# A change to a kernel

A Trainium2 kernel in Tile for eight cores. Each change is traced through the code before it is run; then its result is given, and at the end why.

## The inputs

From the reference program:

~~~python
kernel_name = 'mk_sandwich_d2_jaxref_r8_72d48a'
~~~

The reference program's inputs, by name, type and shape, before any split over the cores:

~~~text
L0_attn_x: bfloat16 [8, 512, 128]
L0_attn_ln1_w: bfloat16 [6, 128]
L0_attn_ln1_b: bfloat16 [6, 128]
L0_attn_wq: bfloat16 [6, 128, 128]
L0_attn_wk: bfloat16 [6, 128, 128]
L0_attn_wv: bfloat16 [6, 128, 128]
L0_attn_wo: bfloat16 [6, 128, 128]
L0_attn_bo: bfloat16 [6, 128]
L0_attn_ln2_w: bfloat16 [6, 128]
L0_attn_ln2_b: bfloat16 [6, 128]
L0_attn_w1: bfloat16 [6, 128, 512]
L0_attn_w2: bfloat16 [6, 512, 128]
L0_ffn_W_fc: bfloat16 [512, 128]
L0_ffn_W_proj: bfloat16 [128, 512]
L1_attn_Win: bfloat16 [128, 128]
L1_attn_bin_: bfloat16 [128]
L1_attn_A_log: bfloat16 [128, 64]
L1_attn_B: bfloat16 [128, 64]
L1_attn_C: bfloat16 [128, 64]
L1_attn_Dp: bfloat16 [128]
L1_attn_dt: bfloat16 [128]
L1_attn_Wout: bfloat16 [128, 128]
L1_attn_bout: bfloat16 [128]
L1_ffn_W_r: bfloat16 [128, 128]
L1_ffn_W_k: bfloat16 [128, 128]
L1_ffn_W_v: bfloat16 [128, 128]
L1_ffn_mu_r: bfloat16 [128]
L1_ffn_mu_k: bfloat16 [128]
~~~

## The kernel

This version passes the check below.

~~~python
import math
import numpy as np
import ml_dtypes
import concourse.bass as bass
import concourse.tile as tile
from concourse import mybir
F = mybir.ActivationFunctionType
A = mybir.AluOpType
AX = mybir.AxisListType
BF = mybir.dt.bfloat16
F32 = mybir.dt.float32
F32R = mybir.dt.float32r
DEPTH = 6
FILLS4 = (4, 2, 0, 4, 0)
FILLS0 = (6, 3, 4, 0, 12)
TF = (4, 3)
FILLS = (4, 2, 0, 4, 0)
NLIM, QLIM = 70.0, 12.0
GROUP = [list(range(8))]
SH = ("core_a", "core_b", "hbm")
def input_shard_spec():
    return {
        "L0_attn_x": (SH, None, None),
        "L1_attn_A_log": (SH, None),
        "L1_attn_B": (SH, None),
        "L1_attn_C": (SH, None),
        "L1_attn_Dp": (SH,),
        "L1_attn_dt": (SH,),
    }
def _spike_thresholds():
    def count(y):
        m, c = 0.0, 0
        for _ in range(5):
            m = 0.9 * m + y - (1.0 if m > 1.0 else 0.0)
            c += m > 1.0
        return c
    th = []
    for k in range(1, 6):
        lo, hi = 0.0, 4.0
        for _ in range(80):
            mid = 0.5 * (lo + hi)
            lo, hi = (lo, mid) if count(mid) >= k else (mid, hi)
        th.append(hi)
    return th
def _consts():
    bf = ml_dtypes.bfloat16
    eye = np.eye(128, dtype=np.float32)
    cen = eye - 1.0 / 128
    blk = np.kron(np.eye(8), np.ones((16, 16))).astype(np.float32)
    small = np.concatenate([eye, cen, blk, 0.5 * cen, np.kron(np.eye(8), np.ones((16, 1)))], axis=1).astype(bf)
    p = np.arange(128)
    f = np.arange(512)
    l = 4 * p[:, None] + np.arange(4)[None, :]
    th = 2 * np.pi * (f + 0.25) / 512
    ang = l[:, :, None] * th[None, None, :]
    fwd = np.stack([np.cos(ang), np.sin(ang)], axis=1).reshape(128, 2 * 4 * 512).astype(bf)
    fp = (np.arange(4)[None, :] * 128 + p[:, None])
    lc = 4 * (np.arange(512) % 128) + np.arange(512) // 128
    ang2 = (2 * np.pi * (fp + 0.25) / 512)[:, :, None] * lc[None, None, :]
    inv = (np.stack([np.cos(ang2), np.sin(ang2)], axis=1) / 512).reshape(128, 2 * 4 * 512).astype(bf)
    return small, fwd, inv
def kernel(tc, ins, outs):
    nc = tc.nc
    small_np, fwd_np, inv_np = _consts()
    small_d = nc.inline_tensor(small_np, name="c_small")
    fwd_d = nc.inline_tensor(fwd_np, name="c_fwd")
    inv_d = nc.inline_tensor(inv_np, name="c_inv")
    TH = _spike_thresholds()
    H2 = range(2)
    with (
        tc.sbuf_pool(name="cst", bufs=1) as cst,
        tc.sbuf_pool(name="wrk", bufs=2) as wrk,
        tc.psum_pool(name="ps", bufs=1) as ps,
        nc.allow_low_precision(reason="bf16 branches"),
        nc.allow_non_contiguous_dma("weights"),
    ):
        V, S, G, T = nc.vector, nc.scalar, nc.gpsimd, nc.tensor
        def mm(out, lhsT, rhs, start=True, stop=True, **k):
            return T.matmul(out, lhsT, rhs, start=start, stop=stop, skip_group_check=True, **k)
        def bank(name, dt=F32, w=512):
            return ps.tile([128, w], dt, name=name, tag="w", bufs=5)
        def bgbank(name, dt=F32, w=512):
            return ps.tile([128, w], dt, name=name, tag="bg", bufs=1)
        def flat(ap):
            return ap.rearrange("p a b -> p (a b)")
        S.preload_act_table_set("natural_log_exp_and_others")
        def D(out, in_):
            nc.sync.dma_start(out=out, in_=in_)
        def D3(out, in_):
            nc.gpsimd.dma_start(out=out, in_=in_)
        x0 = cst.tile([128, 4, 128], BF, name="x0")
        small = cst.tile([128, 520], BF, name="small")
        I, C, BLK, CH, HB = small[:, 0:128], small[:, 128:256], small[:, 256:384], small[:, 384:512], small[:, 512:520]
        rowsA = cst.tile([12, 128], BF, name="rowsA")
        rowsB = cst.tile([18, 128], BF, name="rowsB")
        rowsC = cst.tile([3, 128], BF, name="rowsC")
        wqkv = cst.tile([128, 6, 3, 128], BF, name="wqkv")
        wo2 = cst.tile([128, 6, 5, 128], BF, name="wo2")
        w1 = cst.tile([128, 6, 512], BF, name="w1")
        L = lambda n: ins["L0_attn_" + n]
        D(x0[:], ins["L0_attn_x"][0].rearrange("(p t) c -> p t c", t=4))
        D(small[:], small_d[:, :])
        D3(rowsA[0:6, :], L("ln1_w")[:, :])
        D3(rowsA[6:12, :], L("ln1_b")[:, :])
        for j, n in enumerate(("wq", "wk", "wv")):
            D(wqkv[:, 0, j, :], L(n)[0])
        D3(rowsB[0:6, :], L("ln2_w")[:, :])
        D3(rowsB[6:12, :], L("ln2_b")[:, :])
        D3(rowsB[12:18, :], L("bo")[:, :])
        D(w1[:, 0, :], L("w1")[0])
        D(wo2[:, 0, 0, :], L("wo")[0])
        D(wo2[:, 0, 1:5, :], L("w2")[0].rearrange("(b f) c -> f b c", b=4))
        for j, n in enumerate(("wq", "wk", "wv")):
            D(wqkv[:, 1:6, j, :], L(n)[1:6].rearrange("i p c -> p i c"))
        D(w1[:, 1:6, :], L("w1")[1:6].rearrange("i p c -> p i c"))
        D(wo2[:, 1:6, 0, :], L("wo")[1:6].rearrange("i p c -> p i c"))
        for i in range(1, DEPTH):
            D(wo2[:, i, 1:5, :], L("w2")[i].rearrange("(b f) c -> f b c", b=4))
        ssm = cst.tile([8, 3, 2, 64], BF, name="ssm")
        dtt = cst.tile([8, 2], BF, name="dtt")
        dpr = cst.tile([1, 16], BF, name="dpr")
        binr = cst.tile([1, 128], BF, name="binr")
        for k, n in enumerate(("A_log", "B", "C")):
            D3(ssm[:, k], ins["L1_attn_" + n].rearrange("(h d) n -> d h n", h=2))
        D3(dtt[:], ins["L1_attn_dt"][:].rearrange("(h d) -> d h", h=2))
        D(dpr[:], ins["L1_attn_Dp"][:].unsqueeze(0))
        D(binr[:], ins["L1_attn_bin_"][:].unsqueeze(0))
        for k, n in enumerate(("L1_attn_bout", "L1_ffn_mu_r", "L1_ffn_mu_k")):
            D(rowsC[k:k + 1, :], ins[n][:].unsqueeze(0))
        fcw = cst.tile([128, 4, 128], BF, name="fcw")
        D(fcw[:], ins["L0_ffn_W_fc"].rearrange("(b f) c -> f b c", b=4))
        pjw = cst.tile([128, 512], BF, name="pjw")
        D(pjw[:], ins["L0_ffn_W_proj"][:, :])
        sq5 = cst.tile([128, 5, 128], BF, name="sq5")
        for k, n in enumerate(("L1_attn_Win", "L1_attn_Wout", "L1_ffn_W_r", "L1_ffn_W_k", "L1_ffn_W_v")):
            D(sq5[:, k], ins[n][:, :])
        fwd = cst.tile([128, 2, 4, 512], BF, name="fwd")
        D(fwd[:].rearrange("p a b c -> p (a b c)"), fwd_d[:, :])
        inv = cst.tile([128, 2, 4, 512], BF, name="inv")
        D(inv[:].rearrange("p a b c -> p (a b c)"), inv_d[:, :])
        def const(name, v, dt=F32, w=1):
            t = cst.tile([128, w], dt, name=name)
            V.memset(t[:], v)
            return t
        oc = const("oc", 1.0 / 128, BF)
        o1 = const("o1", 1.0, BF, 128)
        nth = cst.tile([128, 5], F32, name="nth")
        for k in range(5):
            V.memset(nth[:, k:k + 1], -float(TH[k]))
        If = cst.tile([128, 128], F32, name="If")
        bqs = cst.tile([128, 6, 2], F32, name="bqs")
        bs = cst.tile([128, 4, 6], F32, name="bs")
        mv = cst.tile([128, 4, 2], F32, name="mv")
        lv0 = cst.tile([128, 4], F32, name="lv0")
        rs0 = cst.tile([128, 4], F32, name="rs0")
        h0 = cst.tile([128, 4, 128], F32R, name="h0")
        Ir = cst.tile([128, 128], F32R, name="Ir")
        Z = [ps.tile([128, 512], F32, name=f"Z{h}", tag="Z", bufs=2) for h in H2]
        def input_ln():
            for h in H2:
                sl = slice(2 * h, 2 * h + 2)
                for t in (2 * h, 2 * h + 1):
                    V.bn_stats(bs[:, t, :], x0[:, t, :])
                for t in (2 * h, 2 * h + 1):
                    V.bn_aggr(mv[:, t, :], bs[:, t, :])
                S.activation(lv0[:, sl], mv[:, sl, 1], F.Ln, bias=1e-5)
                S.activation(rs0[:, sl], lv0[:, sl], F.Exp, scale=-0.5)
            V.tensor_copy(Ir[:], I)
            for t in range(4):
                V.tensor_scalar(h0[:, t, :], x0[:, t, :], mv[:, t, 0:1], rs0[:, t:t + 1], op0=A.subtract, op1=A.mult)
        def enter():
            for h in H2:
                for t in range(2):
                    mm(Z[h][:, t * 128:t * 128 + 128], h0[:, 2 * h + t, :], Ir[:], start=t == 0)
        ZA = [z[:, 0:256] for z in Z]
        def columns(rows, n, name):
            v = cst.tile([128, n], F32, name=name)
            b = cst.tile([128, n], BF, name=name + "b")
            box = []
            def pe():
                box.append(bank(name + "_p", BF, 1024))
                T.transpose(box[0][:, 0:n], rows[:], I[0:n, 0:n])
            def dve():
                V.tensor_copy(v[:], box[0][:, 0:n])
                V.tensor_copy(b[:], box[0][:, 0:n])
            return v, b, pe, dve
        vA, vAb, vA_pe, vA_dve = columns(rowsA, 12, "vA")
        vB, vBb, vB_pe, vB_dve = columns(rowsB, 18, "vB")
        vC, vCb, vC_pe, vC_dve = columns(rowsC, 3, "vC")
        last = [None]
        def table(name):
            ld = S.preload_act_table_set(name)
            tc.add_manual_dep(ld.ins, last[0].ins.name, mybir.DependencyInfo(mybir.DependencyClass.NoSync, mybir.DependencyReason.DATA))
        def fill(n):
            if n:
                spare = bank("spare")
                for _ in range(n):
                    mm(spare[:, 0:128], I, C)
        def lns(srcs, cb=None, outs_=(None, None), fine=False, e=1e-5, slot=lambda n: None, fills=(0, 0), lead=0, mid=0, after=None):
            cp, sq, r, lv, rs, res = [], [], [], [], [], []
            for h in H2:
                sq.append(wrk.tile([128, 256], BF, name="sq", tag=f"sq{h}"))
                S.activation(sq[h][:], srcs[h], F.Square, bias=0.0 if cb is None else cb)
            slot("c")
            for h in H2:
                cp.append(wrk.tile([128, 256], F32 if fine else BF, name="cp", tag=f"cp{h}{fine}"))
                if cb is None:
                    V.tensor_copy(cp[h][:], srcs[h])
                else:
                    V.tensor_scalar(cp[h][:], srcs[h], cb, None, op0=A.add)
            for h in H2:
                r.append(bank("lnr"))
                for _ in range(0 if h else lead):
                    mm(r[0][:, 0:128], I, C)
                for t in range(2):
                    mm(r[h][:, 256 + t:257 + t], sq[h][:, t * 128:t * 128 + 128], oc[:])
                if h == 0:
                    slot("p")
                    slot("d")
                    fill(mid)
            if not slot("q"):
                fill(fills[0])
            for h in H2:
                lv.append(wrk.tile([128, 2], F32, name="lv", tag=f"lv{h}"))
                S.activation(lv[h][:], r[h][:, 256:258], F.Ln, bias=e)
                rs.append(wrk.tile([128, 2], F32R if fine else BF, name="rs", tag=f"rs{h}{fine}"))
                last[0] = S.activation(rs[h][:], lv[h][:], F.Exp, scale=-0.5)
            slot("a")
            for h in H2:
                for t in range(2):
                    mm(r[h][:, t * 128:t * 128 + 128], rs[h][:, t:t + 1].to_broadcast([128, 128]), Ir[:] if fine else I)
            if not slot("b") and not after:
                fill(fills[1])
            if after:
                after()
            for h in H2:
                o = outs_[h]
                if o is None:
                    o = wrk.tile([128, 256], F32R if fine else BF, name="xn", tag=f"xn{h}{fine}")[:]
                a, b = cp[h][:], r[h][:, 0:256]
                if len(o.shape) == 3:
                    a, b = (v.rearrange("p (a b) -> p a b", a=2) for v in (a, b))
                V.tensor_tensor(o, a, b, op=A.mult)
                res.append(o)
            return res
        P = [{} for _ in range(DEPTH)]
        def row_sums(i):
            P[i]["sm"] = wrk.tile([128, 5], F32, name="sm")
            V.tensor_reduce(P[i]["sm"][:], wo2[:, i], axis=AX.X, op=A.add)
        def prep_pool(i):
            if i:
                prep_wf(i)
                prep_w1(i)
            prep_wo(i)
            if not i:
                prep_w1(i)
        def prep_w1(i):
            w1f = P[i]["w1f"] = cst.tile([128, 512], BF, name=f"w1f{i}")
            G.tensor_scalar(w1f[:], w1[:, i], vB[:, i:i + 1], 0.99, op0=A.mult, op1=A.mult)
        def prep_wo(i):
            d = P[i]
            woc = cst.tile([128, 5, 128], BF, name=f"woc{i}")
            smm = wrk.tile([128, 5], F32, name="smm")
            if "sm" in d:
                G.tensor_scalar(smm[:], d.pop("sm")[:], 1.0 / 128, 1.0, op0=A.mult, op1=A.mult)
            else:
                tr = wrk.tile([128, 5, 128], F32, name="tr")
                src, k, at = wo2[:, i], 64, 0
                while k >= 1:
                    dst = tr[:, :, at:at + k]
                    G.tensor_tensor(dst, src[:, :, 0:k], src[:, :, k:2 * k], op=A.add)
                    src, at, k = dst, at + k, k // 2
                G.tensor_scalar(smm[:].unsqueeze(2), src, 1.0 / 128, 1.0, op0=A.mult, op1=A.mult)
            G.tensor_tensor(woc[:], wo2[:, i], smm[:].unsqueeze(2).to_broadcast([128, 5, 128]), op=A.subtract)
            d["woc"] = woc
        def prep_wf(i):
            wf = cst.tile([128, 3, 128], BF, name=f"wf{i}")
            (V if i == 0 else G).tensor_scalar(flat(wf[:]), flat(wqkv[:, i]), vA[:, i:i + 1], 1.0, op0=A.mult, op1=A.mult)
            P[i]["wf"] = wf
        def u1a(i):
            pb = P[i]["pb"] = bank("pq")
            for k, w in enumerate((0, 2)):
                mm(pb[:, k:k + 1], wqkv[:, i, w, :], vAb[:, 6 + i:7 + i], start=k == 0)
        def u1b(i):
            if "pb" not in P[i]:
                P[i]["pb"] = bank("pq")
            pb = P[i]["pb"]
            for b in range(4):
                mm(pb[:, 2 + b:3 + b], w1[:, i, b * 128:b * 128 + 128], vBb[:, 6 + i:7 + i], start=i == 0 and b == 0)
        def u1(i):
            u1a(i)
            u1b(i)
        def u2a(i):
            V.tensor_copy(bqs[:, i], P[i]["pb"][:, 0:2])
            if i == 0:
                P[i].pop("pb")
        def u2b(i):
            pb = P[i].pop("pb")
            b1 = cst.tile([128, 4], F32, name=f"b1{i}")
            V.tensor_scalar(b1[:], pb[:, 2:6], 0.99, None, op0=A.mult)
            bb = cst.tile([128, 5], BF, name=f"bb{i}")
            V.tensor_copy(bb[:, 0:1], bqs[:, i, 1:2])
            V.tensor_copy(bb[:, 1:5], pb[:, 2:6])
            P[i].update(b1=b1, bb=bb)
        def u2(i):
            u2a(i)
            u2b(i)
        def u3(i):
            pl, bb, woc = P["bg"], P[i]["bb"], P[i]["woc"]
            mm(pl[:, 256:257], woc[:, 0, :], bb[:, 0:1], start=False)
            mm(pl[:, 256:257], C, vBb[:, 12 + i:13 + i], start=False)
            for b in range(4):
                mm(pl[:, 257:258], woc[:, 1 + b, :], bb[:, 1 + b:2 + b], start=False)
        def u4(i):
            pl = P["bg"]
            P[i]["ca"] = cst.tile([128, 1], BF if i else F32, name=f"ca{i}")
            P[i]["cf"] = cst.tile([128, 1], BF, name=f"cf{i}")
            V.tensor_copy(P[i]["ca"][:], pl[:, 256:257])
        def u4b(i):
            pl, d = P["bg"], P[i]
            if i:
                V.tensor_scalar(d["cf"][:], pl[:, 257:258], 0.01, None, op0=A.mult)
            else:
                V.scalar_tensor_tensor(d["cf"][:], pl[:, 257:258], 0.01, d["ca"][:], op0=A.mult, op1=A.add)
        def shift(c):
            for h in H2:
                mm(ZA[h], I, c[:, 0:1].to_broadcast([128, 256]), start=False)
        def u5(i):
            pt = P[i]["pt"] = bgbank("pt", BF, 1024)
            for b in range(4):
                T.transpose(pt[:, b * 128:b * 128 + 128], w1[:, i, b * 128:b * 128 + 128], I)
        def u6(i):
            w1t = P[i]["w1t"] = cst.tile([128, 512], BF, name=f"w1t{i}")
            S.activation(w1t[:], P[i].pop("pt")[:, 0:512], F.Copy)
        def u7(i):
            for b in range(4):
                mm(P["bg"][:, 0:128], P[i]["w1t"][:, b * 128:b * 128 + 128], P[i]["woc"][:, 1 + b, :], start=b == 0)
        def u8(i):
            lin = P[i]["lin"] = cst.tile([128, 128], BF, name=f"lin{i}")
            V.tensor_scalar(lin[:], P["bg"][:, 0:128], vB[:, i:i + 1], 0.01, op0=A.mult, op1=A.mult)
        P = dict(enumerate(P))
        vs = [cst.tile([128, 2, 128], BF, name=f"vs{h}") for h in H2]
        plan = {}
        def layer(i, safe=False, fills=FILLS):
            def at(where):
                def go(eng=""):
                    fs = () if safe else plan.pop((i, where + eng), ())
                    for f in fs:
                        f()
                    return len(fs)
                return go
            d = P[i]
            wf = d["wf"]
            xs = lns(ZA, None, slot=at("ln1"), fills=fills, lead=2 if i else 0)
            if safe:
                km = wrk.tile([128, 3], F32, name="km")
                for h in H2:
                    kT = bank("kT")
                    mm(kT[:, 0:256], wf[:, 1, :], xs[h])
                    V.tensor_reduce(km[:, h:h + 1], kT[:, 0:256], axis=AX.X, op=A.max, negate=True)
                V.tensor_tensor(km[:, 2:3], km[:, 0:1], km[:, 1:2], op=A.min)
                dk = wrk.tile([128, 128], BF, name="dk")
                V.tensor_scalar(dk[:], I, km[:, 2:3], None, op0=A.mult)
                dq = wrk.tile([128, 128], BF, name="dq")
                V.tensor_scalar(dq[:], I, bqs[:, i, 0:1], None, op0=A.mult)
            kq, vp, ek, eq = [], [], [], []
            for h in H2:
                kq.append(bank("kq"))
                vp.append(bank("vp"))
                eq.append(wrk.tile([128, 256], BF, name="eq", tag=f"eq{h}"))
                ek.append(wrk.tile([128, 256], BF, name="ek", tag=f"ek{h}"))
                q, x = kq[h], xs[h]
                mm(q[:, 256:512], wf[:, 0, :], x)
                for t in range(2):
                    mm(q[:, t * 128:t * 128 + 128], x[:, t * 128:t * 128 + 128], wf[:, 1, :], start=False)
                    if safe:
                        mm(q[:, t * 128:t * 128 + 128], o1[:], dk[:], start=False)
                if safe:
                    qt = bank("qt")
                    for t in range(2):
                        mm(qt[:, t * 128:t * 128 + 128], x[:, t * 128:t * 128 + 128], wf[:, 0, :], start=t == 0)
                        mm(qt[:, t * 128:t * 128 + 128], o1[:], dq[:], start=False)
                    nm = wrk.tile([128, 16], F32, name="nm")
                    V.tensor_reduce(nm[:], qt[:, 0:256].rearrange("p (a b) -> p a b", b=16), axis=AX.X, op=A.max, negate=True)
                    nme = wrk.tile([128, 16, 16], BF, name="nme")
                    V.tensor_copy(nme[:], nm[:].unsqueeze(2).to_broadcast([128, 16, 16]))
                    for t in range(2):
                        mm(q[:, 256 + t * 128:384 + t * 128], flat(nme[:, 8 * t:8 * t + 8, :]), I, start=False)
                for t in range(2):
                    mm(vp[h][:, t * 128:t * 128 + 128], x[:, t * 128:t * 128 + 128], wf[:, 2, :], start=t == 0)
            at("mid")("d")
            for h in H2:
                S.activation(eq[h][:], kq[h][:, 256:512], F.Exp, bias=bqs[:, i, 0:1])
                V.tensor_copy(flat(vs[h][:]), vp[h][:, 0:256])
            for h in H2:
                S.activation(ek[h][:], kq[h][:, 0:256], F.Exp)
            def sums(h):
                for t in range(2):
                    mm(vp[h][:, 256 + 8 * t:264 + 8 * t], eq[h][:, t * 128:t * 128 + 128], HB, start=t == 0)
            def spread(h):
                for t in range(2):
                    mm(vp[h][:, t * 128:t * 128 + 128], flat(x_[h][:, 8 * t:8 * t + 8, :]), I, start=False)
            cx = bank("cx")
            def context(h):
                for t in range(2):
                    mm(cx[:, 0:128], vs[h][:, t, :], ek[h][:, t * 128:t * 128 + 128], start=h == 0 and t == 0)
                for t in range(2):
                    mm(cx[:, 128:129], ek[h][:, t * 128:t * 128 + 128], o1[:, 0:1], start=False)
            fill(fills[4])
            sums(0)
            at("mid")("p")
            sums(1)
            at("mid")("q")
            context(0)
            context(1)
            x_, r_ = [], []
            for h in H2:
                r_.append(wrk.tile([128, 16], F32, name="rq", tag=f"rq{h}"))
                V.reciprocal(r_[h][:], vp[h][:, 256:272])
            for h in H2:
                x_.append(wrk.tile([128, 16, 16], BF, name="rse", tag=f"rse{h}"))
            V.tensor_copy(x_[0][:], r_[0][:].unsqueeze(2).to_broadcast([128, 16, 16]))
            S.activation(x_[1][:], r_[1][:].unsqueeze(2).to_broadcast([128, 16, 16]), F.Copy)
            at("post")("d")
            cm = wrk.tile([128, 128], BF, name="cm")
            V.tensor_tensor(cm[:], cx[:, 0:128], BLK, op=A.mult)
            rk = wrk.tile([128, 1], F32, name="rk")
            V.reciprocal(rk[:], cx[:, 128:129])
            at("post")("e")
            spread(0)
            spread(1)
            fill(fills[2])
            mm(cx[:, 256:384], cm[:], d["woc"][:, 0, :], start=False)
            if not at("z")():
                fill(fills[3])
            if i:
                shift(d["ca"])
            M = wrk.tile([128, 128], BF, name="M")
            S.activation(M[:], cx[:, 256:384], F.Copy, scale=rk[:, 0:1])
            for h in H2:
                n_ = wrk.tile([128, 256], BF, name="qn", tag=f"qn{h}")
                V.tensor_tensor(n_[:], eq[h][:], vp[h][:, 0:256], op=A.mult)
                mm(ZA[h], M[:], n_[:], start=False)
            at("late")("d")
            xs = lns(ZA, None if i else d["ca"][:, 0:1], slot=at("ln2"), fills=fills, after=lambda: shift(d["cf"]), lead=6)
            hss = [[], []]
            def hidden(h, b):
                hp = bank("hp")
                mm(hp[:, 0:256], d["w1f"][:, b * 128:b * 128 + 128], xs[h])
                hs = wrk.tile([128, 256], BF, name="hs", tag=f"hs{h}", bufs=4)
                if b % 2:
                    V.tensor_scalar(hs[:], hp[:, 0:256], d["b1"][:, b:b + 1], 0.0, op0=A.add, op1=A.max)
                else:
                    S.activation(hs[:], hp[:, 0:256], F.Relu, bias=d["b1"][:, b:b + 1])
                hss[h].append(hs)
            def back(h, bs):
                for b in bs:
                    mm(ZA[h], d["woc"][:, 1 + b, :], hss[h][b][:], start=False)
            for b in range(4):
                hidden(0, b)
            hidden(1, 0)
            hidden(1, 1)
            hidden(1, 2)
            mm(ZA[0], d["lin"][:], xs[0], start=False)
            hidden(1, 3)
            back(0, range(4))
            mm(ZA[1], d["lin"][:], xs[1], start=False)
            back(1, range(4))
            at("end")("p")
            at("end")("e")
            at("end")("g")
            at("end")("d")
        R = {}
        def flip(src, n, name, dt=BF):
            def pe():
                p = R[name + "p"] = bank(name + "_p", BF, 1024)
                for k in range(n):
                    T.transpose(p[:, k * 128:k * 128 + 128], src(k), I)
            def act():
                o = R[name] = cst.tile([128, n * 128], dt, name=name)
                S.activation(o[:], R.pop(name + "p")[:, 0:n * 128], F.Copy)
            return pe, act
        def out_pe():
            p = R["po"] = bank("po")
            mm(p[:, 0:128], sq5[:, 1, :], C)
            mm(p[:, 128:129], C, vCb[:, 0:1], start=False)
            mm(p[:, 256:384], o1[0:1, :], binr[:], start=False)
        def out_act():
            p = R.pop("po")
            for name, sl, w, dt in (("woutT", slice(0, 128), 128, BF), ("boutc", slice(128, 129), 1, BF), ("binb", slice(256, 384), 128, BF)):
                R[name] = cst.tile([128, w], dt, name=name)
                S.activation(R[name][:], p[:, sl], F.Copy)
        def mix_pool():
            R["mixes"] = []
            for k, at in ((1, 1), (2, 2)):
                wt = R["s4"][:, at * 128:at * 128 + 128]
                a = cst.tile([128, 128], BF, name=f"mixa{k}")
                G.tensor_scalar(a[:], wt, vC[:, k:k + 1], 1.0, op0=A.mult, op1=A.mult)
                om = cst.tile([128, 1], F32, name=f"om{k}")
                G.tensor_scalar(om[:], vC[:, k:k + 1], -1.0, 1.0, op0=A.mult, op1=A.add)
                b = cst.tile([128, 128], BF, name=f"mixb{k}")
                G.tensor_scalar(b[:], wt, om[:, 0:1], 1.0, op0=A.mult, op1=A.mult)
                R["mixes"].append((a, b))
        def k0_pool():
            io = R["io"] = cst.tile([128, 128], F32, name="io")
            G.iota(io[:], [[4, 128]], base=0, channel_multiplier=0, allow_small_or_imprecise_dtypes=True)
            R["wq4"] = cst.tile([128, 8, 2, 4], F32R, name="wq4")
            G.tensor_scalar(R["wq4"][:].rearrange("p a b c -> p (a b c)"), io[:, 0:64], 0.0, 1.0, op0=A.mult, op1=A.mult)
            R["pwe"] = cst.tile([128, 8, 128], F32R, name="pwe")
        def k1_act():
            a1 = R["a1"] = cst.tile([8, 2, 64], F32, name="a1")
            S.activation(a1[:], ssm[:, 0], F.Exp, scale=-1.0)
            dtb = dtt[:].unsqueeze(2).to_broadcast([8, 2, 64])
            ld = R["ld"] = cst.tile([8, 2, 2, 64], F32, name="ld")
            cb = cst.tile([8, 2, 64], F32, name="cb")
            G.tensor_tensor(cb[:], ssm[:, 1], ssm[:, 2], op=A.mult)
            G.tensor_tensor(ld[:, 1], cb[:], dtb, op=A.mult)
            G.tensor_tensor(ld[:, 0], a1[:], dtb, op=A.mult)
        def k2_pe():
            p = R["ltp"] = bank("lt_p")
            for k in range(2):
                T.transpose(p[:, 8 * k:8 * k + 8], R["ld"][:, k].rearrange("d h n -> d (h n)"), If[0:8, 0:8])
            mm(p[:, 16:32], o1[0:1, :], dpr[:], start=False)
        def k3_dve():
            lt = R["lt"] = cst.tile([128, 32], F32, name="lt")
            p = R.pop("ltp")
            V.tensor_copy(lt[:], p[:, 0:32])
            R["lneg"] = cst.tile([128, 8], F32, name="lneg")
            V.tensor_scalar(R["lneg"][:], p[:, 0:8], -1.0, None, op0=A.mult)
        def k4_act(ks):
            def go():
                for k in ks:
                    S.activation(R["pwe"][:, k], R["io"][:], F.Exp, scale=R["lneg"][:, k:k + 1])
            return go
        def k5_act():
            eq4 = cst.tile([128, 4, 8], F32, name="eq4")
            for q in range(4):
                S.activation(eq4[:, q, :], R["lt"][:, 0:8], F.Exp, scale=-float(q))
            for hh in range(2):
                sl = slice(64 * hh, 64 * hh + 64)
                for q in range(4):
                    G.tensor_tensor(R["wq4"][sl, :, hh, q], eq4[sl, q, :], R["lt"][sl, 8:16], op=A.mult)
        kk = cst.tile([128, 4, 16], BF, name="kk")
        def k6_pe(dds):
            for dd in dds:
                mm(P["bg"][:, 384 + dd * 8:392 + dd * 8], R["pwe"][:, dd, :], R["wq4"][:, dd].rearrange("p a b -> p (a b)"), start=False)
        def k7_dve(d0):
            V.tensor_copy(kk[:].rearrange("p q (h d) -> p d h q", h=2)[:, d0:d0 + 4], P["bg"][:, 384 + 8 * d0:416 + 8 * d0].rearrange("p (d h q) -> p d h q", h=2, q=4))
        kmine = cst.tile([128, 128], BF, name="kmine")
        def k8_pe(cs):
            def go():
                p = R["kfp"] = bank("kf_p")
                for fb in range(4):
                    for q in range(4):
                        mm(p[:, fb * 16:fb * 16 + 16], fwd[:, cs, q, fb * 128:fb * 128 + 128], kk[:, q, :], start=q == 0)
            return go
        def k9_dve(cs):
            def go():
                p = R.pop("kfp")
                if cs:
                    V.tensor_copy(kmine[:, 64:128], p[:, 0:64])
                else:
                    dp = R["lt"][:, 16:32].unsqueeze(1).to_broadcast([128, 4, 16])
                    V.tensor_tensor(kmine[:, 0:64].rearrange("p (a b) -> p a b", a=4), p[:, 0:64].rearrange("p (a b) -> p a b", a=4), dp, op=A.add)
            return go
        kall = cst.tile([128, 8, 128], BF, name="kall")
        def kshare():
            with tc.collective(replica_groups=GROUP, shared_outs=[kall[:]], sems=1) as cc:
                (rk_,) = cc.sems
                n_ = cc.remote_dma_broadcast_einops(kall[:], kmine[:], remote_sem=rk_, repeat="R p f -> S p R f")
                cc.wait_inc(rk_, n_, acquire=[kall[:]])
        g4 = cst.tile([128, 4], F32, name="g4")
        gi = cst.tile([1, 1], mybir.dt.int32, name="gi")
        def g1_pool():
            R["sqw"] = cst.tile([128, 6, 256], BF, name="sqw")
            for i in range(DEPTH):
                w = flat(P[i]["wf"][:])[:, 0:256]
                G.tensor_tensor(R["sqw"][:, i], w, w, op=A.mult)
            gb = R["gb"] = cst.tile([128, 6], F32, name="gb")
            G.tensor_tensor(gb[:], bqs[:, :, 0], bqs[:, :, 0], op=A.mult)
            G.tensor_scalar(gb[:], gb[:], 1.0 / QLIM**2, 1.0, op0=A.mult, op1=A.mult)
        def g2_pe():
            p = R["gp"] = bank("gp")
            for i in range(DEPTH):
                for k in range(2):
                    mm(p[:, 2 * i + k:2 * i + k + 1], R["sqw"][:, i, k * 128:k * 128 + 128], o1[:, 0:1], start=i == 0 and k == 0)
        def g3_dve():
            V.tensor_reduce(g4[:, 0:1], R["gb"][:], axis=AX.X, op=A.max)
            V.tensor_reduce(g4[:, 1:2], R.pop("gp")[:, 0:12], axis=AX.X, op=A.max)
            V.scalar_tensor_tensor(g4[:, 3:4], g4[:, 1:2], 128.0 / NLIM**2, g4[:, 0:1], op0=A.mult, op1=A.max)
        def g4_pe():
            T.transpose(P["bg"][0:1, 384:512], g4[:, 3:4], If[:])
        def g5_dve():
            g1 = cst.tile([1, 1], F32, name="g1")
            V.tensor_reduce(g1[:], P["bg"][0:1, 384:512], axis=AX.X, op=A.max)
            V.tensor_scalar(gi[:], g1[:], 1.0, None, op0=A.is_gt)
        def branch_on():
            R["unsafe"] = nc.values_load(gi[0:1, 0:1], min_val=0, max_val=1)
        def bg():
            P["bg"] = bgbank("pl")
        def go(i, where, *fs):
            plan.setdefault((i, where), []).extend(fs)
        U = lambda f, i: (lambda: f(i))
        for j in range(DEPTH):
            if j + 1 < DEPTH:
                go(j, "ln1p" if j else "endp", U(u1, j + 1))
                go(*((j, "midd") if j else (1, "ln1c")), U(u2, j + 1))
                go(j, "endp", U(u5, j + 1))
            go(j, "ln1a", U(u6, j))
            go(j, "midp" if j else "z", bg, U(u7, j))
            go(j, "midq" if j else "z", U(u3, j))
            go(j, "postd" if j else "lated", U(u4, j))
            go(j, "poste" if j else "lated", U(u4b, j))
            go(j, "ln2d", U(u8, j))
        go(0, "ln1q", U(u1b, 0), U(u5, 0))
        go(0, "midd", U(row_sums, 0), U(prep_pool, 0), U(u2b, 0))
        go(0, "ln2d", U(prep_wf, 1), U(prep_w1, 1))
        go(0, "ende", U(row_sums, 1), U(prep_wo, 1))
        go(0, "endg", U(prep_pool, 2), U(prep_pool, 3), U(prep_pool, 4), U(prep_pool, 5))
        go(1, "midp", vC_pe)
        go(1, "ln2d", vC_dve)
        fl = [flip(lambda t: x0[:, t, :], 4, "x0T"), flip(lambda k: fcw[:, k, :], 4, "fcT", F32R),
              flip(lambda k: pjw[:, k * 128:k * 128 + 128], 4, "pjT", F32R), flip(lambda k: sq5[:, (0, 2, 3, 4)[k], :], 4, "s4")]
        for j, (pe, act) in enumerate(fl):
            go(j + 1, "ln2p", pe)
            go(j + 1, "ln2a", act)
        go(4, "ln2a", mix_pool)
        go(5, "ln2p", out_pe)
        go(5, "ln2a", out_act)
        go(0, "ln2a", k1_act)
        go(1, "ln1p", k2_pe)
        go(1, "midd", k3_dve)
        go(2, "ln1a", k4_act((0, 1)))
        go(2, "ln2a", k5_act)
        go(3, "ln1a", k4_act((2, 3)))
        go(4, "ln1a", k4_act((4, 5)))
        go(3, "ln2a", k4_act((6, 7)))
        go(3, "z", lambda: k6_pe((0, 1)))
        go(3, "ln2q", lambda: k6_pe((2, 3)))
        go(4, "z", lambda: k6_pe((4, 5)))
        go(4, "ln2q", lambda: k6_pe((6, 7)))
        go(3, "endd", lambda: k7_dve(0))
        go(4, "endd", lambda: k7_dve(4))
        go(5, "ln1q", k8_pe(0))
        go(5, "lated", k9_dve(0))
        go(4, "midd", g1_pool)
        go(4, "endp", g2_pe)
        go(5, "ln1d", g3_dve)
        go(5, "z", g4_pe, lambda: fill(2))
        go(5, "lated", g5_dve)
        go(5, "endp", branch_on)
        go(5, "ln2q", k8_pe(1))
        go(5, "endd", k9_dve(1), kshare)
        ENG = mybir.EngineType
        with tc.manual_schedule(engines={ENG.PE, ENG.Activation, ENG.DVE, ENG.Pool}):
            G.tensor_copy(If[:], I)
            k0_pool()
            ahead = bank("ahead")
            for _ in range(36):
                mm(ahead[:, 0:128], o1[:], o1[:])
            vA_pe()
            input_ln()
            vA_dve()
            enter()
            vB_pe()
            u1a(0)
            prep_wf(0)
            u2a(0)
            vB_dve()
            layer(0, fills=FILLS0)
            for i in range(1, DEPTH):
                layer(i, fills=FILLS4 if i == 4 else FILLS)
        assert not plan, plan
        kept = {(k, h): cst.tile([128, 256], F32R if k == 1 else BF, name=f"t{k}_{h}") for k in (1, 2, 3) for h in H2}
        mine = [cst.tile([128, 256], BF, name=f"mine{h}") for h in H2]
        def keep(k, h):
            return kept[k, h][:]
        KRR = cst.tile([128, 4, 2, 128], BF, name="KRR")
        KII = cst.tile([128, 4, 2, 128], BF, name="KII")
        def rest():
            with tc.manual_schedule(engines={ENG.PE, ENG.Activation, ENG.DVE, ENG.Pool}):
                tail()
        def tail():
            x0T, fcT, pjT, woutT, boutc, binb = (R[n] for n in ("x0T", "fcT", "pjT", "woutT", "boutc", "binb"))
            winT, wvT, mixes = R["s4"][:, 0:128], R["s4"][:, 384:512], R["mixes"]
            kv = kall[:].rearrange("p r (s d) -> p s r d", s=8)
            XA = [Z[h][:, 256:512] for h in H2]
            fo = bgbank("fo")
            def fold(h, tk, start=False, eye=I):
                for t in range(2):
                    dst = fo[:, (1 - h) * 256 + t * 128:(1 - h) * 256 + t * 128 + 128]
                    if tk is None:
                        mm(dst, I, x0[:, 2 * h + t, :], start=start and t == 0)
                    else:
                        mm(dst, tk[h][:, t * 128:t * 128 + 128], eye, start=False)
            def slots(**k):
                return lambda n: k[n]() if n in k else None
            def first(h):
                mm(XA[h], C, x0T[:, h * 256:h * 256 + 256], stop=False)
            t1 = lns(ZA, None, [keep(1, h) for h in H2], fine=True, fills=(TF[0], 1), mid=3, slot=slots(b=lambda: (first(0), first(1))))
            for h in H2:
                mm(XA[h], Ir[:], t1[h], start=False)
            h2s = [[], []]
            zs = lns(XA, fine=True, fills=TF, lead=4, mid=3)
            late = []
            for h in H2:
                for b in range(4):
                    hp = bank("hp2")
                    mm(hp[:, 0:256], fcT[:, b * 128:b * 128 + 128], zs[h])
                    h2 = wrk.tile([128, 256], F32R, name="h2", tag=f"h2{h}", bufs=4)
                    hr = wrk.tile([128, 256], F32, name="hr", tag="hr", bufs=6)
                    if (h, b) == (0, 0):
                        V.tensor_scalar(hr[:], hp[:, 0:256], 0.0, None, op0=A.max)
                    else:
                        S.activation(hr[:], hp[:, 0:256], F.Relu)
                    if (h, b) == (1, 2):
                        late.append((h2, hr))
                    else:
                        (G if (h, b) in ((0, 1), (1, 0)) else V).tensor_tensor(h2[:], hr[:], hr[:], op=A.mult)
                    h2s[h].append(h2)
            for h2, hr in late:
                S.activation(h2[:], hr[:], F.Square)
            for cs in H2:
                G.tensor_copy(KRR[:, :, cs, :].rearrange("p s (r d) -> p s r d", r=8), kv[:, 0:4])
                G.tensor_copy(KII[:, :, cs, :].rearrange("p s (r d) -> p s r d", r=8), kv[:, 4:8])
            yp = [bank("yp") for h in H2]
            cn = [bank("cnt") for h in H2]
            for h in H2:
                for n, b in enumerate(((0, 2, 1, 3), (1, 0, 2, 3))[h]):
                    mm(yp[h][:, 0:256], pjT[:, b * 128:b * 128 + 128], h2s[h][b][:], start=n == 0)
            for h in (1, 0):
                fold(h, None, h == 1)
                fold(h, t1, eye=Ir[:])
            seen = [0, 0]
            for h, k in ((0, 0), (0, 1), (1, 0), (0, 2), (1, 1), (0, 3), (1, 2), (0, 4), (1, 3), (1, 4)):
                sk = wrk.tile([128, 256], BF, name="sk", tag=f"sk{h}", bufs=5)
                sign = h == 1
                if sign:
                    S.activation(sk[:], yp[h][:, 0:256], F.Sign, bias=-float(TH[k]))
                else:
                    V.tensor_scalar(sk[:], yp[h][:, 0:256], float(TH[k]), None, op0=A.is_gt)
                mm(cn[h][:, 0:256], CH if sign else C, sk[:], start=seen[h] == 0, stop=seen[h] == 4)
                seen[h] += 1
            t2 = lns([c[:, 0:256] for c in cn], None, [keep(2, h) for h in H2], e=25e-5, fills=TF, lead=3, mid=3)
            for h in H2:
                mm(XA[h], I, t2[h], start=False)
            u = wrk.tile([128, 4, 128], BF, name="u")
            zs = lns(XA, fills=TF, lead=4, mid=3)
            for h in H2:
                up = bank("up")
                for t in range(2):
                    mm(up[:, t * 128:t * 128 + 128], zs[h][:, t * 128:t * 128 + 128], winT, start=t == 0)
                V.tensor_tensor(u[:, 2 * h:2 * h + 2], up[:, 0:256].rearrange("p (a b) -> p a b", a=2), binb[:].unsqueeze(1).to_broadcast([128, 2, 128]), op=A.add)
            ufs = [bank("uf") for g in H2]
            yts = [bank("yt") for h in H2]
            def forward(g, ts):
                for fb in range(2):
                    for cs in range(2):
                        at = (2 * fb + cs) * 128
                        f0 = (2 * g + fb) * 128
                        for t in ts:
                            mm(ufs[g][:, at:at + 128], fwd[:, cs, t, f0:f0 + 128], u[:, t, :], start=t == 0 and fb == 0 and cs == 0)
            def middle(g):
                p = ufs[g]
                us = wrk.tile([128, 2, 2, 128], BF, name="us")
                for a in range(2):
                    S.activation(flat(us[:, a]), p[:, a * 256:a * 256 + 256], F.Copy)
                parts = (slice(0, 1), slice(1, 2)) if g == 0 else (slice(0, 2),)
                pa = wrk.tile([128, 2, 2, 128], BF, name="pa")
                pb = wrk.tile([128, 2, 2, 128], BF, name="pb")
                for sl in parts:
                    fs = slice(2 * g + sl.start, 2 * g + sl.stop)
                    V.tensor_tensor(pa[:, sl], us[:, sl], KRR[:, fs], op=A.mult)
                    V.tensor_tensor(pb[:, sl], us[:, sl], KII[:, fs], op=A.mult)
                yr = wrk.tile([128, 2, 128], BF, name="yr")
                yi = wrk.tile([128, 2, 128], BF, name="yi")
                V.tensor_tensor(yr[:], pa[:, :, 0], pb[:, :, 1], op=A.subtract)
                V.tensor_tensor(yi[:], pa[:, :, 1], pb[:, :, 0], op=A.add)
                return yr, yi
            def inverse(g, ys_, hs_):
                for h in hs_:
                    for cs in H2:
                        for fb in range(2):
                            mm(yts[h][:, 0:256], ys_[cs][:, fb, :], inv[:, cs, 2 * g + fb, h * 256:h * 256 + 256], start=g == 0 and cs == 0 and fb == 0)
            forward(0, (0, 1))
            forward(0, (2, 3))
            forward(1, range(4))
            fold(1, t2)
            fold(0, t2)
            y0 = middle(0)
            y1 = middle(1)
            inverse(0, y0, H2)
            ops = []
            for h in H2:
                inverse(1, y1, [h])
                ys = wrk.tile([128, 256], BF, name="ys", tag=f"ys{h}")
                S.activation(ys[:], yts[h][:, 0:256], F.Copy)
                ops.append((bank("op"), ys))
            for o, ys in ops:
                mm(o[:, 0:256], I, boutc[:, 0:1].to_broadcast([128, 256]))
                mm(o[:, 0:256], woutT[:], ys[:], start=False)
            t3 = lns([o[:, 0:256] for o, _ in ops], None, [keep(3, h) for h in H2], fills=TF, lead=2, mid=3)
            for h in H2:
                mm(XA[h], I, t3[h], start=False)
            z3 = wrk.tile([128, 4, 130], BF, name="z3")
            V.memset(z3[:, 3, 0:2], 0.0)
            bsb = wrk.tile([128, 512], F32, name="bsb")
            lns(XA, None, [z3[:, 2 * h:2 * h + 2, 2:130] for h in H2], fills=(0, 2), lead=4, mid=3, slot=slots(q=lambda: fold(1, t3), b=lambda: fold(0, t3)))
            S.activation(bsb[:], fo[:], F.Copy)
            cur = lambda s: z3[:, s, 2:130]
            prv = lambda s: z3[:, s - 1, 2:130] if s else z3[:, 3, 1:129]
            (ra, rb), (ka, kb) = mixes
            w = lambda name, h, dt=F32: wrk.tile([128, 256], dt, name=name, tag=f"{name}{h}")
            k2, rg = {}, {}
            for h in (1, 0):
                rp, kp = bank("rp"), bank("kp")
                for s_ in (2 * h, 2 * h + 1):
                    dst = rp[:, s_ % 2 * 128:s_ % 2 * 128 + 128]
                    mm(dst, cur(s_), ra[:], start=s_ % 2 == 0)
                    mm(dst, prv(s_), rb[:], start=False)
                for s_ in (2 * h, 2 * h + 1):
                    dst = kp[:, s_ % 2 * 128:s_ % 2 * 128 + 128]
                    mm(dst, ka[:], cur(s_), start=s_ % 2 == 0)
                    mm(dst, kb[:], prv(s_), start=False)
                e = rg[h] = w("e", h)
                S.activation(e[:], rp[:, 0:256], F.Exp, scale=-1.0)
                V.tensor_scalar(e[:], e[:], 1e18, None, op0=A.min)
                kr = w("kr", h, BF)
                if h == 0:
                    S.activation(rg[1][:], rg[1][:], F.Ln, bias=1.0)
                    S.activation(rg[1][:], rg[1][:], F.Exp, scale=-1.0)
                S.activation(kr[:], kp[:, 0:256], F.Relu)
                k2[h] = w("k2", h, BF)
                if h:
                    V.tensor_tensor(k2[h][:], kr[:], kr[:], op=A.mult)
            S.activation(rg[0][:], rg[0][:], F.Ln, bias=1.0)
            S.activation(rg[0][:], rg[0][:], F.Exp, scale=-1.0)
            def product(h):
                vv = bank("vv")
                for t in range(2):
                    mm(vv[:, t * 128:t * 128 + 128], k2[h][:, t * 128:t * 128 + 128], wvT, start=t == 0)
                ov = wrk.tile([128, 2, 128], F32, name="ov", tag=f"ov{h}")
                if h:
                    V.tensor_tensor(flat(ov[:]), rg[h][:], vv[:, 0:256], op=A.mult)
                else:
                    vc = w("vc", h)
                    S.activation(vc[:], vv[:, 0:256], F.Copy)
                    G.tensor_tensor(flat(ov[:]), rg[h][:], vc[:], op=A.mult)
                return ov
            def stats(h, ov):
                b6 = wrk.tile([128, 2, 6], F32, name="b6", tag=f"b6{h}")
                m2 = wrk.tile([128, 2, 2], F32, name="m2", tag=f"m2{h}")
                for t in range(2):
                    V.bn_stats(b6[:, t, :], ov[:, t, :])
                for t in range(2):
                    V.bn_aggr(m2[:, t, :], b6[:, t, :])
                l_ = wrk.tile([128, 2], F32, name="l4", tag=f"l4{h}")
                S.activation(l_[:], m2[:, :, 1], F.Ln, bias=1e-5)
                r_ = wrk.tile([128, 2], F32, name="r4", tag=f"r4{h}")
                S.activation(r_[:], l_[:], F.Exp, scale=-0.5)
                return ov, m2, r_
            def finish(h, ov, m2, r_):
                ce = wrk.tile([128, 2, 128], F32, name="ce", tag=f"ce{h}")
                for t in range(2):
                    V.tensor_scalar(ce[:, t, :], ov[:, t, :], m2[:, t, 0:1], None, op0=A.subtract)
                at = (1 - h) * 256
                for t in range(2):
                    c = slice(t * 128, t * 128 + 128)
                    V.scalar_tensor_tensor(mine[h][:, c], ce[:, t, :], r_[:, t:t + 1], bsb[:, at + t * 128:at + t * 128 + 128], op0=A.mult, op1=A.add)
            o1_ = product(1)
            V.tensor_tensor(k2[0][:], kr[:], kr[:], op=A.mult)
            o0_ = product(0)
            finish(1, *stats(1, o1_))
            finish(0, *stats(0, o0_))
        with tc.If(R["unsafe"] < 1) as cmp:
            rest()
        with cmp.Else():
            enter()
            for i in range(DEPTH):
                layer(i, safe=True)
            rest()
        every = [cst.tile([128, 8, 256], BF, name=f"every{h}") for h in H2]
        with tc.collective(replica_groups=GROUP, shared_outs=[every[1][:], every[0][:]], sems=2) as cc:
            n_ = [cc.remote_dma_broadcast_einops(every[h][:], mine[h][:], remote_sem=cc.sems[h], repeat="R p f -> S p R f") for h in (1, 0)]
            for h in (1, 0):
                cc.wait_inc(cc.sems[h], n_[1 - h], acquire=[every[h][:]])
        for h in (1, 0):
            nc.sync.dma_start(out=outs[0].rearrange("b (p t) c -> p b t c", t=4)[:, :, 2 * h:2 * h + 2, :], in_=every[h][:].rearrange("p r (t c) -> p r t c", t=2))
~~~

## The check

Each version is built for the chip and then run in the instruction-level simulator with its race detector on. The run must end, and the outputs must be finite and agree with the reference within bounds. A version can fail by a data race, a semaphore race, a deadlock, NaN or inf, wrong values, a read of memory that it has not written, or a refusal by the build. The simulator fills memory that was never written with NaN and refuses most reads of bytes that still belong to an earlier tile. Tile gives a tile its slot at its first write; tiles of one tag take their slots in the order in which the code first writes them, while other ready work may be reordered; a deadlock over slots is found when the kernel is built.

## Change 1, to the kernel above

~~~diff
--- before.py
+++ after.py
@@ -351,7 +351,7 @@
                 return go
             d = P[i]
             wf = d["wf"]
-            xs = lns(ZA, None, slot=at("ln1"), fills=fills, lead=2 if i else 0)
+            xs = lns(ZA, None, slot=at("ln1"), fills=fills)
             if safe:
                 km = wrk.tile([128, 3], F32, name="km")
                 for h in H2:
@@ -544,8 +544,8 @@
         def k6_pe(dds):
             for dd in dds:
                 mm(P["bg"][:, 384 + dd * 8:392 + dd * 8], R["pwe"][:, dd, :], R["wq4"][:, dd].rearrange("p a b -> p (a b)"), start=False)
-        def k7_dve(d0):
-            V.tensor_copy(kk[:].rearrange("p q (h d) -> p d h q", h=2)[:, d0:d0 + 4], P["bg"][:, 384 + 8 * d0:416 + 8 * d0].rearrange("p (d h q) -> p d h q", h=2, q=4))
+        def k7_dve(d0, d1):
+            V.tensor_copy(kk[:].rearrange("p q (h d) -> p d h q", h=2)[:, d0:d1], P["bg"][:, 384 + 8 * d0:384 + 8 * d1].rearrange("p (d h q) -> p d h q", h=2, q=4))
         kmine = cst.tile([128, 128], BF, name="kmine")
         def k8_pe(cs):
             def go():
@@ -605,7 +605,7 @@
             if j + 1 < DEPTH:
                 go(j, "ln1p" if j else "endp", U(u1, j + 1))
                 go(*((j, "midd") if j else (1, "ln1c")), U(u2, j + 1))
-                go(j, "endp", U(u5, j + 1))
+                go(j + 1, "ln1p", U(u5, j + 1))
             go(j, "ln1a", U(u6, j))
             go(j, "midp" if j else "z", bg, U(u7, j))
             go(j, "midq" if j else "z", U(u3, j))
@@ -635,17 +635,16 @@
         go(3, "ln1a", k4_act((2, 3)))
         go(4, "ln1a", k4_act((4, 5)))
         go(3, "ln2a", k4_act((6, 7)))
-        go(3, "z", lambda: k6_pe((0, 1)))
-        go(3, "ln2q", lambda: k6_pe((2, 3)))
-        go(4, "z", lambda: k6_pe((4, 5)))
-        go(4, "ln2q", lambda: k6_pe((6, 7)))
-        go(3, "endd", lambda: k7_dve(0))
-        go(4, "endd", lambda: k7_dve(4))
+        go(3, "ln2q", lambda: k6_pe((0, 1)))
+        go(4, "z", lambda: k6_pe((2, 3)))
+        go(4, "ln2q", lambda: k6_pe((4, 5, 6, 7)))
+        go(3, "endd", lambda: k7_dve(0, 2))
+        go(4, "endd", lambda: k7_dve(2, 8))
         go(5, "ln1q", k8_pe(0))
         go(5, "lated", k9_dve(0))
-        go(4, "midd", g1_pool)
-        go(4, "endp", g2_pe)
-        go(5, "ln1d", g3_dve)
+        go(3, "midd", g1_pool)
+        go(4, "ln1q", g2_pe)
+        go(4, "endd", g3_dve)
         go(5, "z", g4_pe, lambda: fill(2))
         go(5, "lated", g5_dve)
         go(5, "endp", branch_on)
@@ -791,13 +790,15 @@
             y1 = middle(1)
             inverse(0, y0, H2)
             ops = []
+            outs2 = [bank("op") for h in H2]
+            for o in outs2:
+                mm(o[:, 0:256], I, boutc[:, 0:1].to_broadcast([128, 256]))
             for h in H2:
                 inverse(1, y1, [h])
                 ys = wrk.tile([128, 256], BF, name="ys", tag=f"ys{h}")
                 S.activation(ys[:], yts[h][:, 0:256], F.Copy)
-                ops.append((bank("op"), ys))
+                ops.append((outs2[h], ys))
             for o, ys in ops:
-                mm(o[:, 0:256], I, boutc[:, 0:1].to_broadcast([128, 256]))
                 mm(o[:, 0:256], woutT[:], ys[:], start=False)
             t3 = lns([o[:, 0:256] for o, _ in ops], None, [keep(3, h) for h in H2], fills=TF, lead=2, mid=3)
             for h in H2:
~~~

### Trace

1. The diff in order.
   - `layer`: the first `lns` loses `lead=2 if i else 0`, so two filler matmuls into `r[0]` (tag `w`) go.
   - `k7_dve(d0, d1)`: variable range of `kk` and of columns `384 + 8*d0 : 384 + 8*d1` of `P["bg"]`.
   - `u5(j + 1)` moves from `(j, "endp")` to `(j + 1, "ln1p")`; it writes `pt`, tag `bg`, bufs=1.
   - `k6_pe`: (0,1) at (3,"ln2q"), (2,3) at (4,"z"), (4..7) at (4,"ln2q"); `k7_dve` takes (0,2) in layer 3 and (2,8) in layer 4.
   - `g1_pool` moves (4,"midd") to (3,"midd"), `g2_pe` (4,"endp") to (4,"ln1q"), `g3_dve` (5,"ln1d") to (4,"endd").
   - Tail: both `op` banks (tag `w`) and the `boutc` matmuls come before `inverse(1, ...)`.

2. Filler. `for _ in range(0 if h else lead): mm(r[0][:, 0:128], I, C)` writes columns 0:128, which are later overwritten by the `rs` matmul with `start=True`. The statistics use columns 256:258. With lead=0 the bank's first write is the sum at 256, also `start=True`. No value depends on the filler.

3. Does `pt` still arrive before `u6`? Layer 1 has at "ln1p": `u5(1)`, `u1(2)`, `k2_pe`. Then `u6(1)` sits at "ln1a", after it, and `bg` creates `pl` at "midp". Slot order on tag `bg`: pt1, pl1, pt2, pl2, and so on. pt4 now waits for `k7_dve(0, 2)` of layer 3, which comes earlier in the code. For layer 5, pt5 waits for `k7_dve(2, 8)` at (4,"endd"), also earlier. For layer 0, `u5(0)` stays at "ln1q" and pt1 waits for u8(0) at "ln2d". No cycle is formed.

4. `k6`/`k7` columns. Layer 3: `k6_pe((0, 1))` writes 384:400 of pl3; `k7_dve(0, 2)` reads 384 to 400. Layer 4: dd=2,3 write 400:416 at "z", dd=4..7 write 416:448 at "ln2q"; `k7_dve(2, 8)` reads 400:448. Exactly covered. Accumulation: `u7` opens pl with `start=b == 0`; the Trainium skill's PSUM page says that such a write clears the bits of the whole 2 KiB bank on the quadrants, so the later `start=False` writes overwrite at fresh columns. No later start hits that bank: u3 and k6 use start=False.
   Sources: `pwe` 0,1 at (2,"ln1a"), 2,3 at (3,"ln1a"), 6,7 at (3,"ln2a"), 4,5 at (4,"ln1a"). Each precedes its reader; `wq4` comes from (2,"ln2a"). `kk` is complete before `k8_pe` in layer 5. Shapes: [128, d1-d0, 2, 4] both sides.

5. Slots of tag `w`, 5 in all, while `gp` lives from (4,"ln1q") to (4,"endd"). Layer 4 first `lns`: r0, pq5, r1, gp, then `spare` from `fill(2)` at "b". Next kq0, vp0, kq1 take the slots of r0, r1 and spare as they free; vp1 is the sixth claimant and waits for pq5. Its reader `u2(5)` runs on DVE right after the xs multiplies and needs nothing from vp1, so PE waits and then proceeds. `cx` waits for kq0, freed by the `ek` activation of h=0, whose inputs precede. The second `lns` holds gp, r0, s4p, r1, with cx released by M. The eight `hp` banks then cycle through four slots, released by their Relu readers. `g3_dve` at "endd" needs only gp and `gb`. The suspicion of a slot cycle closes here.

6. Inputs of `g1_pool` at (3,"midd"). It loops over `P[i]["wf"]` for i 0..5: `prep_wf(0)` is called before layer 0, `prep_pool(2..5)` sit at (0,"endg"), `prep_wf(1)` at (0,"ln2d"), so all six exist.
   It also does `G.tensor_tensor(gb[:], bqs[:, :, 0], bqs[:, :, 0], op=A.mult)`, all six columns. Who writes `bqs[:, i]`? Only `u2a(i)`: `V.tensor_copy(bqs[:, i], P[i]["pb"][:, 0:2])`. The schedule: `u2a(0)` before layer 0, `u2(1)` at (1,"ln1c"), and for j≥1 `u2(j+1)` at (j,"midd"): `u2(2)` in layer 1, `u2(3)` in layer 2, `u2(4)` in layer 3, `u2(5)` in layer 4.
   At (3,"midd") the list is `u2(4)`, then `g1_pool`. So index 4 is ready and index 5 is not: `u1(5)` is only at (4,"ln1p") and its copy at (4,"midd"). Could some memset cover it? `bqs = cst.tile([128, 6, 2], F32, name="bqs")` has none.

7. Can order rescue it? The dependency tracked is by program order: the read at layer 3 precedes the write at layer 4, giving a write-after-read edge, which makes the late copy wait for the bad read. Under `manual_schedule` for Pool and DVE, the read therefore comes first on every schedule. In the earlier arrangement, `g1_pool` followed `u2(5)` in the same (4,"midd") list.
   The bytes of `bqs[:, 5, 0]` are thus never written when read; the simulator fills them with NaN. The product goes to `gb`, then to `V.tensor_reduce(g4[:, 0:1], R["gb"][:] ...)`, then `g4`, `gi` and the branch. The outputs themselves do not take data from `gb`, only the `unsafe` choice.

8. Tail banks. `outs2` are first written after `inverse(0, y0, H2)`; live then: yts0, yts1, op0, op1, with ufs released by the `us` activations that precede. Each `op` bank gets `start=True` from the `boutc` matmul and later `start=False` from `woutT`; nothing starts in those banks between. `lnr` r0 takes the fifth slot and r1 that of a finished `yts`. This closes.

9. Weighing. The `op`, `bg` and `w` changes hold. The certain fault is `g1_pool` in layer 3 reading column 5 of `bqs` before `u2(5)` has written it, on every schedule. The forecast is a read of never written memory; the NaN it carries could instead be what is reported on the way, as a second possibility. A comparison with NaN might let the right branch through numerically, but the unwritten read is a failure by itself.

Verdict before the run: it reads memory that it has not written, or goes out of bounds (chance of passing: 4 in 100).

### Result

The version read memory that it had not written, or went out of bounds.

~~~text
concourse.bass_interp.WorkerFailure: Worker process crashed during simulation: 1 (exit code 1), 2 (exit code 1), 3 (exit code 1), 4 (exit code 1), 5 (exit code 1), 6 (exit code 1), 7 (exit code 1), 8 (exit code 1)
Worker 1 raised RuntimeError: Attempt to read data for sbuf tensor bqs_173 (id: 27) accessed memory that's partially uninitialized
(The other workers' errors are in this exception's `raised`, and on stderr.)
~~~

## Trying a fix

Step 6 found this fault: `bqs` in Worker 1's message, printed as `bqs_173` (id: 27), is the tile whose column 5 `g1_pool` reads. A repair must put only the `gb` arithmetic after `u2(5)`; the `sqw` squares can stay in layer 3, as `g2_pe` needs them early.

~~~diff
--- before.py
+++ after.py
@@ -577,4 +577,5 @@
                 w = flat(P[i]["wf"][:])[:, 0:256]
                 G.tensor_tensor(R["sqw"][:, i], w, w, op=A.mult)
+        def g1b_pool():
             gb = R["gb"] = cst.tile([128, 6], F32, name="gb")
             G.tensor_tensor(gb[:], bqs[:, :, 0], bqs[:, :, 0], op=A.mult)
@@ -644,4 +645,5 @@
         go(5, "lated", k9_dve(0))
         go(3, "midd", g1_pool)
+        go(4, "midd", g1b_pool)
         go(4, "ln1q", g2_pe)
         go(4, "endd", g3_dve)
~~~

The loop registers `u2(5)` at (4,"midd") before `g1b_pool`, so all six columns of `bqs` are written when `gb` is computed, and `g3_dve` reads `gb` later, at (4,"endd"). No tile is added. Pool gains a wait on DVE's copy, which needs nothing from later Pool work, so no cycle appears. The remaining risk is a second fault in the moved `k6`/`k7` work or the tail's `op` banks, which the crash could have hidden; their order and columns hold on a recount. Chance of passing: 90 in 100.

The patched version passed the check.

The pass confirms that `gb` formed after `u2(5)` has all six `bqs` columns; the patched version was not run on a chip. The patch cures the fault. It gives up only the layer 3 place of the three `gb` lines, so the change's move of that part is undone, while the `sqw` squares keep their earlier place. The printed code shows no other place with this slip.

## Why change 1 failed

The rule that decides the case comes from the message and the check: every byte of a Pool `tensor_tensor` operand must be written before it is read, and such an operand that spans all layers needs every layer's writer before it. Before the change, the order within the (4, "midd") list gave that.

A run on a chip would be affected too (not run): it would square whatever bytes lie in column 5. Through `gb`, `g4` and `gi` that value feeds `tc.If(R["unsafe"] < 1)`, so the guard would ignore layer 5's real query bias and could take the wrong arm.

The trace in hindsight. The forecast was right by the real cause, and step 6 decided it.

Step 5's slot count holds: `gp` keeps one slot until (4, "endd"), and the `hp` banks have the other four once the `xs` multiplies have read `r0` and `r1` and the `s4` activation has read its bank. Step 8 is incomplete: in the `t3` call, `mid=3` makes `fill(mid)` claim a `spare` bank between `r0` and `r1`, so `r1` is not the next claimant after `r0`. Nothing reads that `spare`, so its slot comes free after its own matmuls and the conclusion stands.

The patched version keeps the bank, `k6`/`k7`, `u5` and `outs2` changes, and its pass settles those doubts in the simulator.

To carry over. When a computation is moved to an earlier layer, check each operand that it reads against the writers of every part of that operand: here one operand (`wf`) was complete and another (`bqs`) lacked its last column.
